# A change to a kernel

A Trainium2 kernel in Tile for eight cores. Each change is traced through the code before it is run; then its result is given, and at the end why.

## The inputs

From the reference program:

~~~python
kernel_name = 'mk_cond_seq_d1_seqx_r2_4bd396'
~~~

The reference program's inputs, by name, type and shape, before any split over the cores:

~~~text
x: bfloat16 [8, 1024, 512]
cond_1024: bfloat16 [8, 512]
L0_cond_Wqkv: bfloat16 [512, 1536]
L0_cond_Wproj: bfloat16 [512, 512]
L0_cond_bproj: bfloat16 [512]
L0_cond_W1: bfloat16 [512, 2048]
L0_cond_b1: bfloat16 [2048]
L0_cond_W2: bfloat16 [2048, 512]
L0_cond_b2: bfloat16 [512]
L0_cond_g1: bfloat16 [512]
L0_cond_be1: bfloat16 [512]
L0_cond_g2: bfloat16 [512]
L0_cond_be2: bfloat16 [512]
L0_cond_Wada: bfloat16 [512, 3072]
L0_cond_bada: bfloat16 [3072]
~~~

## The kernel

This version passes the check below.

~~~python
from concourse import mybir
import concourse.bass as bass
from concourse.masks import make_identity
from concourse.kernels.custom_comms.operand import DstId, remote_transfer
from concourse.libnrt import PhysicalAddress, get_dma_mask_from_physical, logical_to_physical_core_id
BF = mybir.dt.bfloat16
F32 = mybir.dt.float32
ACT = mybir.ActivationFunctionType
OP = mybir.AluOpType
P = 128
D = 512
T = 1024
NT = T // P
BLK = 256
NB = T // BLK
EPS = 1e-5
N_EARLY = 16
SCALE = 32 ** -0.5
GROUPS = [list(range(8))]
def input_shard_spec():
    r8 = ("core_a", "core_b", "hbm")
    return {"x": (r8, None, None), "cond_1024": (r8, None)}
def send_to_rank0(tc, every, y, out, engine):
    nc = tc.nc
    with tc.collective(replica_groups=GROUPS, shared_outs=[every], sems=1, alternate_barrier_sems=True) as cc:
        (recv,) = cc.sems
        for arm in tc.SwitchCoreId([mybir.EngineType.Pool, mybir.EngineType.SP], n=128):
            r = arm.logical % 8
            first = arm.logical - r
            me = int(arm) % 128
            if r == 0:
                inc = 0
                for q in range(1, 8):
                    src = logical_to_physical_core_id(first + q, arm.node_id_4)
                    inc += bin(get_dma_mask_from_physical(src, me)).count("1")
                nc.sync.dma_start(out=out[0], in_=y)
                cc.wait_entry_barrier(synchronizes=[every])
                cc.wait_inc(recv, inc, acquire=[every])
                nc.sync.dma_start(out=out[1:8].rearrange("r p f -> p r f"), in_=every)
            else:
                root = logical_to_physical_core_id(first, arm.node_id_4)
                pa = PhysicalAddress.from_phys(root, node_id=arm.node_id_4)
                cc.remote_dma_fused([remote_transfer(
                    dst_ids=[DstId(rid=pa.rid, pnc=pa.pnc)], dma_engine_mask=get_dma_mask_from_physical(me, root),
                    remote_sem=recv.sem, src=y, dst=every[:, r - 1])])
class Op:
    __slots__ = ("engs", "dur", "deps", "emit", "prio", "take", "give", "mode", "lat", "end", "left", "users", "name",
                 "pairs")
    def __init__(self, **k):
        for f in self.__slots__:
            setattr(self, f, k.get(f))
class Sched:
    MODE_SWITCH = 0.11
    def __init__(self):
        self.ops = []
        self.now = 0.0
        self.bank_free = [0.0] * 8
        self.bank_owner = [None] * 8
        self.limit = {}
        self.used = {}
    def op(self, engs, dur, deps, emit, prio, take=None, give=(), mode=None, lat=None, name="", at=None):
        if lat is None:
            lat = {"pe": 0.23, "act": 0.2, "dve": 0.17, "pool": 0.15, "dma": 0.0}[engs[0]]
        o = Op(engs=engs, dur=dur, deps=[d for d in deps if d is not None], emit=emit, prio=prio, take=take,
               give=list(give), mode=mode, lat=lat, name=name, users=[])
        if at is not None:
            o.end = at
        self.ops.append(o)
        return o
    def run(self):
        free = {"pe": 0.0, "act": 0.0, "dve": 0.0, "pool": 0.0}
        pending = []
        for n, o in enumerate(self.ops):
            if o.end is None:
                pending.append((o.prio, n, o))
        pending.sort(key=lambda z: z[:2])
        banks_of = {}
        mode = None
        t = 0.0
        events = sorted({o.end for o in self.ops if o.end is not None} | {0.0})
        import heapq
        heapq.heapify(events)
        queues = {e: [z for z in pending if e in z[2].engs] for e in free}
        todo = len(pending)
        self.t = 0.0
        while todo:
            assert events, [z[2].name for z in pending if z[2].end is None][:10]
            t = heapq.heappop(events)
            while events and events[0] <= t + 1e-9:
                heapq.heappop(events)
            self.now = t
            for e in ("act", "pe", "dve", "pool"):
                if free[e] > t + 1e-9:
                    continue
                q = queues[e]
                pick = None
                for i, (pr, n, o) in enumerate(q):
                    if o.end is not None:
                        continue
                    if any(d.end is None or d.end > t + 1e-9 for d in o.deps):
                        continue
                    if o.take:
                        tag, k = o.take
                        avail = [b for b in range(8) if self.bank_owner[b] is None and self.bank_free[b] <= t + 1e-9]
                        if len(avail) < k or self.used.get(tag, 0) + k > self.limit.get(tag, 8):
                            continue
                    pick = (i, o)
                    break
                if pick is None:
                    continue
                i, o = pick
                del q[i]
                if o.take:
                    tag, k = o.take
                    avail.sort(key=lambda b: self.bank_free[b])
                    got = avail[:k]
                    for b in got:
                        self.bank_owner[b] = o
                    banks_of[o] = got
                    self.used[tag] = self.used.get(tag, 0) + k
                dur = o.dur() if callable(o.dur) else o.dur
                if e == "pe":
                    if t < 14:
                        dur *= 1.5
                    if o.mode != mode:
                        dur += self.MODE_SWITCH
                    mode = o.mode
                free[e] = t + dur
                o.end = t + dur + o.lat
                heapq.heappush(events, free[e])
                heapq.heappush(events, o.end)
                for src, sel in o.give:
                    bl = banks_of[src]
                    for b in (bl if sel is None else [bl[sel]]):
                        self.bank_owner[b] = None
                        self.bank_free[b] = o.end
                        self.used[src.take[0]] -= 1
                o.emit(*( [banks_of[o]] if o.take else [] ), **({"eng": e} if len(o.engs) > 1 else {}))
                todo -= 1
                for qq in queues.values():
                    if qq is not q:
                        for k2, z in enumerate(qq):
                            if z[2] is o:
                                del qq[k2]
                                break
                heapq.heappush(events, t)
        self.t = max(free.values())
def kernel(tc, ins, outs):
    with tc.manual_schedule():
        _kernel(tc, ins, outs)
def _kernel(tc, ins, outs):
    nc = tc.nc
    pe, dve, act, pool, sp = nc.tensor, nc.vector, nc.scalar, nc.gpsimd, nc.sync
    W = {k[len("L0_cond_"):]: v for k, v in ins.items() if k.startswith("L0_cond_")}
    x_d, cond_d, out_d = ins["x"], ins["cond_1024"], outs[0]
    with (
        tc.sbuf_pool(name="const", bufs=1) as cp,
        tc.sbuf_pool(name="work", bufs=2) as wp,
        tc.psum_pool(name="ps", bufs=1) as pp,
    ):
        ident = cp.tile([P, P], BF, name="ident")
        make_identity(nc, ident[:])
        prm = cp.tile([52, P], BF, name="prm")
        xs = cp.tile([P, NT, D], BF, name="xs")
        wada_a = cp.tile([P, 4, 1024], BF, name="wada_a", tag="wada")
        wada_ga = cp.tile([P, 4, D], BF, name="wada_ga")
        wada_gm = cp.tile([P, 4, D], BF, name="wada_gm")
        wq = cp.tile([P, 4, D], BF, name="wq")
        wk = cp.tile([P, 4, D], BF, name="wk")
        wv = cp.tile([P, 4, D], BF, name="wv")
        wproj = cp.tile([P, 4, D], BF, name="wproj")
        w1 = cp.tile([P, 4, 2048], BF, name="w1")
        w2 = cp.tile([P, 16, D], BF, name="w2")
        rows = cp.tile([P, 4, D], BF, name="rows")
        def prow(v, lo, n):
            return v[lo * P:(lo + n) * P].rearrange("(n p) -> n p", p=P)
        bada = W["bada"]
        act.dma_start(out=prm[0:4, :], in_=cond_d[0].rearrange("(n p) -> n p", p=P))
        act.dma_start(out=prm[4:12, :], in_=prow(bada, 0, 8))
        act.dma_start(out=prm[12:16, :], in_=prow(W["g1"], 0, 4))
        act.dma_start(out=prm[16:20, :], in_=prow(W["be1"], 0, 4))
        xt = x_d[0].rearrange("(t p) d -> p t d", p=P)
        wa = W["Wada"].rearrange("(k p) n -> p k n", p=P)
        wqkv = W["Wqkv"].rearrange("(k p) n -> p k n", p=P)
        sp.dma_start(out=xs[:, 0:2], in_=xt[:, 0:2])
        sp.dma_start(out=wada_a[:], in_=wa[:, :, 0:1024])
        sp.dma_start(out=wk[:], in_=wqkv[:, :, 512:1024])
        sp.dma_start(out=wq[:], in_=wqkv[:, :, 0:512])
        sp.dma_start(out=wv[:], in_=wqkv[:, :, 1024:1536])
        sp.dma_start(out=xs[:, 2:8], in_=xt[:, 2:8])
        sp.dma_start(out=wada_ga[:], in_=wa[:, :, 1024:1536])
        sp.dma_start(out=wproj[:], in_=W["Wproj"].rearrange("(k p) n -> p k n", p=P))
        act.dma_start(out=prm[20:24, :], in_=prow(W["g2"], 0, 4))
        act.dma_start(out=prm[24:28, :], in_=prow(W["be2"], 0, 4))
        act.dma_start(out=prm[28:44, :], in_=prow(W["b1"], 0, 16))
        act.dma_start(out=prm[44:52, :], in_=prow(bada, 12, 8))
        sp.dma_start(out=w1[:], in_=W["W1"].rearrange("(k p) n -> p k n", p=P))
        sp.dma_start(out=wada_gm[:], in_=wa[:, :, 2560:3072])
        sp.dma_start(out=w2[:], in_=W["W2"].rearrange("(k p) n -> p k n", p=P))
        for i, r in enumerate((W["bproj"][:], W["b2"][:], bada[1024:1536], bada[2560:3072])):
            pool.dma_start(out=rows[:, i], in_=r.partition_broadcast(P))
        mhalf = cp.tile([P, 1], F32, name="mhalf")
        dve.memset(mhalf[:], -0.5)
        bank = [pp.tile([P, 512], F32, name=f"bank{i}") for i in range(8)]
        def b16(i):
            return bank[i][:].bitcast(BF).rearrange("p (f c) -> p f c", c=BLK)
        def b2(i):
            return bank[i][:].rearrange("p (m c) -> p m c", c=BLK)
        xn = [cp.tile([P, 2, D], BF, name=f"xn{i}") for i in range(2)]
        qT = cp.tile([P, 4, T], BF, name="qT")
        kT = cp.tile([P, 4, T], BF, name="kT")
        v = cp.tile([P, NT, 16, 33], BF, name="v")
        pool.memset(v[:, :, :, 32:33], 1.0)
        res = cp.tile([P, NT, D], F32, name="res")
        xm2T = cp.tile([P, 4, T], BF, name="xm2T")
        xmT = [cp.tile([P, 4, BLK], BF, name=f"xmT{i}") for i in range(2)]
        oT = [cp.tile([P, 4, BLK], BF, name=f"oT{i}") for i in range(2)]
        ot = [cp.tile([P, 2, D], BF, name=f"ot{i}") for i in range(2)]
        rlall = cp.tile([P, 16, 2, 4], F32, name="rlall")
        xn2 = [cp.tile([P, 2, D], BF, name=f"xn2_{i}") for i in range(2)]
        NPT = 5
        pts = [cp.tile([P, 4, 512], BF, name=f"pt{i}") for i in range(NPT)]
        hb = cp.tile([P, 16, 512], BF, name="hb")
        S = Sched()
        S.limit = {"pvl": 2, "f": 2, "s": 8}
        def arrive(us, nm):
            return S.op(("dma",), 0, [], None, 0, at=us, name=nm)
        LD = {k: arrive(t, k) for k, t in dict(prm=3.2, x0=3.3, wada=7.0, wk=9.0, wq=10.5, wv=12.0, x1=15.0, ga=17.0,
                                               wproj=19.0, prm2=8.0, rows=9.0, w1=26.0, gm=28.0, w2=35.0,
                                               wadam=38.0).items()}
        def o_ln(src, b, dst, deps, prio, war=[]):
            t0 = 2 * b
            st = wp.tile([P, 2, 6], F32, name="st", bufs=4)
            mv = wp.tile([P, 2, 2], F32, name="mv", bufs=4)
            rs = wp.tile([P, 2], F32, name="rs", bufs=4)
            ag = []
            for i in range(2):
                s_ = S.op(("dve",), .6, [deps[i]], lambda i=i: dve.bn_stats(out=st[:, i], in_=src[:, t0 + i]), prio)
                ag.append(S.op(("dve",), .08, [s_], lambda i=i: dve.bn_aggr(out=mv[:, i], in_=st[:, i]), prio))
            e = S.op(("dve",), .08, ag, lambda: dve.tensor_scalar(
                out=rs[:], in0=mv[:, :, 1], scalar1=EPS, scalar2=None, op0=OP.add), prio)
            r = S.op(("pool",), .4, [e], lambda: pool.tensor_tensor(
                out=rs[:], in0=rs[:], in1=mhalf[:].to_broadcast([P, 2]), op=OP.pow), prio)
            return [S.op(("dve",), .45, [r] + war, lambda i=i: dve.tensor_scalar(
                out=dst[:, i], in0=src[:, t0 + i], scalar1=mv[:, i, 0:1], scalar2=rs[:, i:i + 1],
                op0=OP.subtract, op1=OP.mult), prio) for i in range(2)]
        def o_transpose(src, dst, AB, deps, prio, engs):
            def em(bk):
                for i in range(2):
                    for f in range(4):
                        pe.transpose(b16(bk[0])[:, f, i * P:(i + 1) * P], src[:, i, f * P:(f + 1) * P], ident[:])
                box.append(bk[0])
            box = []
            tp = S.op(("pe",), .6, deps, em, prio, take=("f", 1), mode="F")
            out = []
            prev = []
            for f in range(4):
                def ev(f=f, eng=engs[0]):
                    A, B = AB()
                    i_ = b16(box[0])[:, f]
                    if eng == "act":
                        act.activation(out=dst[:, f], in_=i_, func=ACT.Identity, scale=A[:, f:f + 1], bias=B[:, f:f + 1])
                    else:
                        dve.tensor_scalar(out=dst[:, f], in0=i_, scalar1=A[:, f:f + 1], scalar2=B[:, f:f + 1],
                                          op0=OP.mult, op1=OP.add)
                out.append(S.op(engs, .45, [tp], ev, prio))
            S.op(("dve",), 0.0, out, lambda: None, prio, give=[(tp, None)], lat=0.0)
            return out
        cols = cp.tile([P, 52], F32, name="cols")
        th = cp.tile([P, 4], F32, name="th")
        ch = cp.tile([P, 4], F32, name="ch")
        sT = cp.tile([P, 4], BF, name="sT")
        sRep = cp.tile([P, 4, P], BF, name="sRep")
        def o_cols(lo, hi, n, deps, prio):
            box = []
            def em(bk):
                box.append(bk[0])
                pe.transpose(bank[bk[0]][:].bitcast(BF)[:, 0:n], prm[0:n, :], ident[0:n, 0:n])
            a = S.op(("pe",), .1, deps, em, prio, take=("f", 1), mode="F")
            return S.op(("dve",), .12, [a], lambda: dve.tensor_copy(
                out=cols[:, lo:hi], in_=bank[box[0]][:].bitcast(BF)[:, lo:hi]), prio, give=[(a, None)])
        c1 = o_cols(0, 20, 20, [LD["prm"]], 0)
        x1_ = S.op(("act",), .25, [c1], lambda: act.activation(
            out=th[:], in_=cols[:, 0:4], func=ACT.Tanh, scale=0.5), 0)
        x2_ = S.op(("dve",), .08, [c1], lambda: dve.tensor_scalar(
            out=ch[:], in0=cols[:, 0:4], scalar1=0.5, scalar2=None, op0=OP.mult), 0)
        o_sT = S.op(("dve",), .08, [x1_, x2_], lambda: dve.scalar_tensor_tensor(
            out=sT[:], in0=th[:], scalar=1.0, in1=ch[:], op0=OP.add, op1=OP.mult), 0)
        def em_rep():
            for k in range(4):
                dve.tensor_copy(out=sRep[:, k], in_=sT[:, k:k + 1].to_broadcast([P, P]))
        o_rep = S.op(("dve",), .6, [o_sT], em_rep, 3)
        def o_mod(wt_, c_bada, c_g, c_be, nm, deps, prio, then=None):
            box = []
            m = cp.tile([P, 8], F32, name=f"m{nm}")
            A = cp.tile([P, 4], F32, name=f"A{nm}")
            B = cp.tile([P, 4], F32, name=f"B{nm}")
            def em(bk):
                box.append(bk[0])
                wt = wt_()
                for j in range(8):
                    for k in range(4):
                        pe.matmul(bank[bk[0]][:, j:j + 1], lhsT=wt[:, k, j * P:(j + 1) * P], rhs=sT[:, k:k + 1],
                                  start=(k == 0), stop=(k == 3))
            a = S.op(("pe",), 1.2, deps, em, prio, take=("f", 1), mode="F")
            def em2():
                dve.tensor_tensor(out=m[:], in0=bank[box[0]][:, 0:8], in1=cols[:, c_bada:c_bada + 8], op=OP.add)
                dve.scalar_tensor_tensor(out=A[:], in0=m[:, 4:8], scalar=1.0, in1=cols[:, c_g:c_g + 4],
                                         op0=OP.add, op1=OP.mult)
                dve.scalar_tensor_tensor(out=B[:], in0=m[:, 4:8], scalar=1.0, in1=cols[:, c_be:c_be + 4],
                                         op0=OP.add, op1=OP.mult)
                dve.tensor_tensor(out=B[:], in0=B[:], in1=m[:, 0:4], op=OP.add)
                if then:
                    then()
            return S.op(("dve",), .7, [a], em2, prio, give=[(a, None)]), (A, B)
        late = []
        def load_m():
            late.append(cp.tile([P, 4, 1024], BF, name="wada_m", tag="wada"))
            sp.dma_start(out=late[0][:], in_=wa[:, :, 1536:2560])
        om1, AB1 = o_mod(lambda: wada_a, 4, 12, 16, "1", [o_sT, LD["wada"]], 0, load_m)
        c2 = o_cols(20, 52, 52, [LD["prm2"], c1], 4)
        om2, AB2 = o_mod(lambda: late[0], 44, 20, 24, "2", [o_sT, LD["wadam"], c2], 8)
        gate = [cp.tile([P, D], BF, name=f"gate{i}") for i in range(2)]
        gb = [cp.tile([P, D], BF, name=f"gb{i}") for i in range(2)]
        def o_gate(wt, n, deps, prio):
            box = []
            def em(bk):
                box.append(bk[0])
                for k in range(4):
                    pe.matmul(bank[bk[0]][:], lhsT=sRep[:, k], rhs=wt[:, k], start=(k == 0), stop=(k == 3))
            a = S.op(("pe",), 1.05, deps, em, prio, take=("f", 1), mode="F")
            g = S.op(("dve",), .6, [a, LD["rows"]], lambda: dve.tensor_tensor(
                out=gate[n][:], in0=bank[box[0]][:], in1=rows[:, 2 + n], op=OP.add), prio, give=[(a, None)])
            h = S.op(("dve",), .34, [g], lambda: dve.tensor_tensor(
                out=gb[n][:], in0=gate[n][:], in1=rows[:, n], op=OP.mult), prio)
            return g, h
        oga, ogba = o_gate(wada_ga, 0, [o_rep, LD["ga"]], 6)
        ogm, ogbm = o_gate(wada_gm, 1, [o_rep, LD["gm"]], 7)
        o_wproj = [S.op(("dve",), .34, [oga, LD["wproj"]], lambda k=k: dve.tensor_tensor(
            out=wproj[:, k], in0=wproj[:, k], in1=gate[0][:], op=OP.mult), 6.5) for k in range(4)]
        o_w2 = [S.op(("pool",), 1.15, [ogm, LD["w2"]], lambda k=k: pool.tensor_tensor(
            out=w2[:, k], in0=w2[:, k], in1=gate[1][:], op=OP.mult), 30) for k in range(16)]
        o_res = [S.op(("pool",), 1.15, [ogba, LD["x1"]], lambda t=t: pool.tensor_tensor(
            out=res[:, t], in0=xs[:, t], in1=gb[0][:], op=OP.add), 20 + t) for t in range(NT)]
        QKV = {}
        def evac(out, in_, eng):
            if eng == "act":
                act.copy(out=out, in_=in_)
            else:
                dve.tensor_copy(out=out, in_=in_)
        xm_users = {}
        xn_users = {}
        def o_qkv(b):
            pr = 2 + b * .1
            ln = o_ln(xs, b, xn[b % 2], [LD["x0"] if b == 0 else LD["x1"]] * 2, 0 if b == 0 else 1.5 + b, xn_users.get(b - 2, []))
            xt_ = xmT[b % 2]
            engs = ("act", "dve")
            xm = o_transpose(xn[b % 2], xt_, lambda: AB1, ln + [om1] + xm_users.get(b - 2, []), pr, engs)
            xn_users[b] = xm
            qk = {}
            users = []
            for half in range(2):
                for wt, dst, nm in ((wk, kT, "wk"), (wq, qT, "wq")):
                    box = []
                    def em(bk, box=box, wt=wt, half=half, xt_=xt_):
                        box.append(bk[0])
                        emm(0, box, wt, half, xt_)
                    def emm(m, box, wt, half, xt_):
                        g = half * 2 + m
                        for k in range(4):
                            pe.matmul(b2(box[0])[:, m], lhsT=wt[:, k, g * P:(g + 1) * P], rhs=xt_[:, k],
                                      start=(k == 0), stop=(k == 3))
                    a = S.op(("pe",), .53, xm + [LD[nm]], em, pr, take=("f", 1), mode="F")
                    a2 = S.op(("pe",), .53, [a], lambda box=box, wt=wt, half=half, xt_=xt_: emm(1, box, wt, half, xt_),
                              pr - .05, mode="F")
                    a.lat = 0
                    e = S.op(engs, .6, [a2], lambda eng=engs[0], box=box, dst=dst, half=half: evac(
                        dst[:, half * 2:half * 2 + 2, b * BLK:(b + 1) * BLK], b2(box[0]), eng), pr, give=[(a, None)])
                    qk[(nm, half)] = e
                    users += [a, a2]
            vv = []
            for i in range(2):
                box = []
                def emv(h, box, i, xt_):
                    for k in (2 * h, 2 * h + 1):
                        pe.matmul(bank[box[0]][:], lhsT=xt_[:, k, i * P:(i + 1) * P], rhs=wv[:, k],
                                  start=(k == 0), stop=(k == 3))
                def em(bk, box=box, i=i, xt_=xt_):
                    box.append(bk[0])
                    emv(0, box, i, xt_)
                a = S.op(("pe",), .53, xm + [LD["wv"]], em, pr, take=("f", 1), mode="F")
                a.lat = 0
                a2 = S.op(("pe",), .53, [a], lambda box=box, i=i, xt_=xt_: emv(1, box, i, xt_), pr - .05, mode="F")
                vv.append(S.op(engs, .6, [a2], lambda eng=engs[0], box=box, i=i: evac(
                    v[:, 2 * b + i, :, 0:32], bank[box[0]][:].rearrange("p (h d) -> p h d", d=32), eng),
                    pr, give=[(a, None)]))
                users += [a, a2]
            xm_users[b] = users
            QKV[b] = (qk, vv)
        for b in range(NB):
            o_qkv(b)
        steps = [(b, g, s) for b in range(NB) for g in range(4) for s in range(b + 1)]
        pt_users = {}
        all_exp = []
        o_oT = {}
        oT_users = {}
        ot_users = {}
        acc_box = {}
        def pieces(b, s):
            if s == 0:
                return [(2 * b, 0, 0, BLK), (2 * b + 1, P, BLK, P)]
            return [(2 * s - 2, 0, 0, BLK), (2 * s - 1, 0, BLK, BLK)]
        def acc_view(b, g):
            return bank[acc_box[(b, g)][0]][:, 0:264].rearrange("p (t j c) -> p t j c", t=2, j=4)
        prev_pv = None
        prev_S = None
        for si, st in enumerate(steps):
            b, g, s = st
            n = 384 if s == 0 else 512
            pt = pts[si % NPT]
            half = g // 2
            kdeps = [QKV[bb][0][("wk", half)] for bb in range(b + 1)] + [QKV[b][0][("wq", half)]]
            box = []
            def emS(bk, box=box, b=b, g=g, s=s):
                box.extend(bk)
                for (kt, q0, c0, w) in pieces(b, s):
                    for j in range(4):
                        r = slice(32 * j, 32 * j + 32)
                        pe.matmul(bank[bk[j]][:, c0:c0 + w], lhsT=kT[r, g, kt * P:(kt + 1) * P],
                                  rhs=qT[r, g, b * BLK + q0:b * BLK + q0 + w],
                                  start=True, stop=True, skip_group_check=True)
            o_s = S.op(("pe",), n * .000514 + .02, kdeps + [prev_S], emS, .5 + si * .001, take=("s", 4), mode="R",
                       name=f"S{st}")
            prev_S = o_s
            ex = []
            for j in range(4):
                ex.append(S.op(("act",), .05 + n / 1200, [o_s] + pt_users.get(si - NPT, []),
                               lambda j=j, pt=pt, n=n, box=box: act.activation(
                                   out=pt[:, j, 0:n], in_=bank[box[j]][:, 0:n], func=ACT.Exp, scale=SCALE),
                               .5 + si * .001, give=[(o_s, j)], name=f"E{st}{j}"))
            all_exp.append(ex[-1])
            ready = ex
            if s == 0:
                ready = []
                for hh in range(2):
                    def emk(hh=hh, pt=pt):
                        dg = pt[:, 2 * hh:2 * hh + 2].rearrange("p h (a c) -> p (h a) c", c=BLK)[:, :, 0:P]
                        pool.affine_select(out=dg, in_=dg, pattern=[[0, 4], [1, P]], channel_multiplier=-1,
                                           base=0, compare_op=OP.is_ge, fill=0.0)
                    ready.append(S.op(("pool",), .6, ex[2 * hh:2 * hh + 2], emk, .5))
            if s == 0:
                acc_box[(b, g)] = []
            def emPV(bk=None, b=b, g=g, s=s, pt=pt):
                if bk is not None:
                    acc_box[(b, g)].append(bk[0])
                acc = acc_view(b, g)
                for i, (kt, q0, c0, w) in enumerate(pieces(b, s)):
                    for qt in range(q0 // P, 2):
                        for j in range(4):
                            pe.matmul(acc[:, qt, j], lhsT=pt[:, j, c0 + qt * P - q0:c0 + qt * P - q0 + P],
                                      rhs=v[:, kt, 4 * g + j], start=(s == 0 and i == 0 and qt == 0 and j == 0),
                                      stop=(s == b and i == 1 and qt == 1 and j == 3), skip_group_check=True)
            vdeps = [e for bb in range(b + 1) for e in QKV[bb][1]]
            o_pv = S.op(("pe",), (12 if s == 0 else 16) * .026, ready + vdeps + [prev_pv], emPV, .8 + si * .001,
                        take=("pvl", 1) if s == 0 else None, mode="F", name=f"PV{st}")
            if s == 0:
                first_pv = o_pv
            prev_pv = o_pv
            pt_users[si] = [o_pv]
            if s == b:
                r = S.op(("dve",), .12, [o_pv], lambda b=b, g=g: dve.reciprocal(
                    out=rlall[:, 4 * b + g], in_=acc_view(b, g)[:, :, :, 32]), 1)
                def em_o(b=b, g=g):
                    dve.tensor_tensor(out=ot[b % 2][:, :, g * P:(g + 1) * P].rearrange("p t (j d) -> p t j d", d=32),
                                      in0=acc_view(b, g)[:, :, :, 0:32],
                                      in1=rlall[:, 4 * b + g].unsqueeze(3).to_broadcast([P, 2, 4, 32]), op=OP.mult)
                o_oT[(b, g)] = S.op(("dve",), .34, [r] + ot_users.get(b - 2, []), em_o, 1, give=[(first_pv, None)])
            if s == b and g == 3:
                pr = 10 + b
                x1s = []
                oT_users[b] = []
                tbox = []
                def em_t(bk, b=b, tbox=tbox):
                    tbox.append(bk[0])
                    for i in range(2):
                        for f in range(4):
                            pe.transpose(b16(bk[0])[:, f, i * P:(i + 1) * P], ot[b % 2][:, i, f * P:(f + 1) * P], ident[:])
                o_t = S.op(("pe",), .55, [o_oT[(b, gg)] for gg in range(4)], em_t, pr, take=("f", 1), mode="F")
                ot_users[b] = [o_t]
                o_te = [S.op(("act", "dve"), .5, [o_t] + oT_users.get(b - 2, []), lambda eng, b=b, h=h, tbox=tbox: evac(
                    oT[b % 2][:, 2 * h:2 * h + 2], b16(tbox[0])[:, 2 * h:2 * h + 2], eng), pr) for h in range(2)]
                S.op(("dve",), 0.0, o_te, lambda: None, pr, give=[(o_t, None)], lat=0.0)
                for i in range(2):
                    t = 2 * b + i
                    bx = []
                    def emp(h, bx, i, b=b):
                        for gg in (2 * h, 2 * h + 1):
                            pe.matmul(bank[bx[0]][:], lhsT=oT[b % 2][:, gg, i * P:(i + 1) * P], rhs=wproj[:, gg],
                                      start=(gg == 0), stop=(gg == 3))
                    def emp0(bk, bx=bx, i=i, emp=emp):
                        bx.append(bk[0])
                        emp(0, bx, i)
                    a = S.op(("pe",), .53, o_te + o_wproj, emp0, pr, take=("f", 1), mode="F")
                    a.lat = 0
                    a2 = S.op(("pe",), .53, [a], lambda bx=bx, i=i, emp=emp: emp(1, bx, i), pr - .5, mode="F")
                    oT_users[b] += [a, a2]
                    x1s.append(S.op(("dve",), .6, [a2, o_res[t]], lambda bx=bx, t=t: dve.tensor_tensor(
                        out=res[:, t], in0=bank[bx[0]][:], in1=res[:, t], op=OP.add), pr, give=[(a, None)]))
                xx = xn2[b % 2]
                ln = o_ln(res, b, xx, x1s, pr)
                for i in range(2):
                    t = 2 * b + i
                    o_res.append(S.op(("pool",), 1.15, [ogbm] + ln, lambda t=t: pool.tensor_tensor(
                        out=res[:, t], in0=res[:, t], in1=gb[1][:], op=OP.add), 40))
                QKV[("m", b)] = o_transpose(xx, xm2T[:, :, b * BLK:(b + 1) * BLK], lambda: AB2, ln + [om2], pr, ("dve",))
        r2 = o_res[NT:]
        last_exp = all_exp[-1]
        gates_ = [last_exp]
        hb_users = []
        for c in range(2):
            h_ready = []
            for n in range(16):
                box = []
                stash = []
                def em(bk, box=box, n=n, c=c, stash=stash):
                    box.append(bk[0])
                    for k in range(4):
                        pe.matmul(bank[bk[0]][:], lhsT=w1[:, k, n * P:(n + 1) * P], rhs=xm2T[:, k, c * 512:(c + 1) * 512],
                                  start=(k == 0), stop=(k == 3))
                early = c == 0 and n < N_EARLY
                a = S.op(("pe",), 1.06, QKV[("m", 2 * c)] + QKV[("m", 2 * c + 1)] + [LD["w1"]] + ([] if early else gates_), em,
                         50 + 40 * c + n, take=("f", 1), mode="F", name=f"W1{c}{n}")
                if early:
                    d_ = S.op(("dve",), .65, [a, c2] + hb_users, lambda n=n, box=box: dve.tensor_scalar(
                        out=hb[:, n], in0=bank[box[0]][:], scalar1=cols[:, 28 + n:29 + n], scalar2=None, op0=OP.add),
                        50 + n, give=[(a, None)])
                    h_ready.append(S.op(("act",), .55, [d_] + gates_, lambda n=n: act.activation(
                        out=hb[:, n], in_=hb[:, n], func=ACT.Gelu), 50 + n))
                else:
                    h_ready.append(S.op(("act",), .57, [a, c2] + hb_users, lambda n=n, box=box: act.activation(
                        out=hb[:, n], in_=bank[box[0]][:], func=ACT.Gelu, bias=cols[:, 28 + n:29 + n]),
                        50 + 40 * c + n, give=[(a, None)]))
            users = []
            for i in range(4):
                t = 4 * c + i
                box = []
                prev = None
                for q in range(4):
                    def em(bk=None, box=box, i=i, q=q):
                        if bk is not None:
                            box.append(bk[0])
                        for n in range(4 * q, 4 * q + 4):
                            pe.matmul(bank[box[0]][:], lhsT=hb[:, n, i * P:(i + 1) * P], rhs=w2[:, n],
                                      start=(n == 0), stop=(n == 15))
                    a = S.op(("pe",), 1.06, h_ready[4 * q:4 * q + 4] + o_w2[4 * q:4 * q + 4] + [prev], em,
                             70 + 40 * c + i - (.5 if q else 0), take=("f", 1) if q == 0 else None, mode="F", lat=0 if q < 3 else None)
                    if q == 0:
                        a0 = a
                    prev = a
                    users.append(a)
                def em_y(t=t, box=box):
                    y = wp.tile([P, D], BF, name="y", bufs=3)
                    dve.tensor_tensor(out=y[:], in0=bank[box[0]][:], in1=res[:, t], op=OP.add)
                    every = wp.tile([P, 7, D], BF, name="every", bufs=2)
                    send_to_rank0(tc, every[:], y[:], out_d[:, t * P:(t + 1) * P, :], sp)
                S.op(("dve",), .6, [prev, r2[t]], em_y, 70 + 40 * c + i, give=[(a0, None)])
            hb_users = users
        S.run()
~~~

## The check

Each version is built for the chip and then run in the instruction-level simulator with its race detector on. The run must end, and the outputs must be finite and agree with the reference within bounds. A version can fail by a data race, a semaphore race, a deadlock, NaN or inf, wrong values, a read of memory that it has not written, or a refusal by the build. The simulator fills memory that was never written with NaN and refuses most reads of bytes that still belong to an earlier tile. Tile gives a tile its slot at its first write; tiles of one tag take their slots in the order in which the code first writes them, while other ready work may be reordered; a deadlock over slots is found when the kernel is built. The race detector takes semaphore waits and drains, with what follows from them, as order. Queue order serves between TensorE's matmuls and transposes, except in the row-tile case below; on another engine it does not order a compute instruction's write after an earlier compute instruction's read, whatever the distance. It also counts as data races, when nothing orders them, two engines on one PSUM bank and 32-partition quadrant, reads included; two matmuls from different row tiles of one tiling mode into one bank and quadrant; and two Pool instructions in which different Q7 cores both read or both write the same 16 partitions, the cores being counted from each operand's start partition. A wait on an engine's compute instruction covers its earlier compute instructions. Most reads of SBUF or PSUM bytes last written under another tensor's name are refused, padding included.

## Change 1, to the kernel above

~~~diff
--- before.py
+++ after.py
@@ -20,7 +20,7 @@
 def input_shard_spec():
     r8 = ("core_a", "core_b", "hbm")
     return {"x": (r8, None, None), "cond_1024": (r8, None)}
-def send_to_rank0(tc, every, y, out, engine):
+def send_to_rank0(tc, every, y, out):
     nc = tc.nc
     with tc.collective(replica_groups=GROUPS, shared_outs=[every], sems=1, alternate_barrier_sems=True) as cc:
         (recv,) = cc.sems
@@ -338,8 +338,6 @@
         ogm, ogbm = o_gate(wada_gm, 1, [o_rep, LD["gm"]], 7)
         o_wproj = [S.op(("dve",), .34, [oga, LD["wproj"]], lambda k=k: dve.tensor_tensor(
             out=wproj[:, k], in0=wproj[:, k], in1=gate[0][:], op=OP.mult), 6.5) for k in range(4)]
-        o_w2 = [S.op(("pool",), 1.15, [ogm, LD["w2"]], lambda k=k: pool.tensor_tensor(
-            out=w2[:, k], in0=w2[:, k], in1=gate[1][:], op=OP.mult), 30) for k in range(16)]
         o_res = [S.op(("pool",), 1.15, [ogba, LD["x1"]], lambda t=t: pool.tensor_tensor(
             out=res[:, t], in0=xs[:, t], in1=gb[0][:], op=OP.add), 20 + t) for t in range(NT)]
         QKV = {}
@@ -543,26 +541,32 @@
             users = []
             for i in range(4):
                 t = 4 * c + i
-                box = []
-                prev = None
-                for q in range(4):
-                    def em(bk=None, box=box, i=i, q=q):
-                        if bk is not None:
-                            box.append(bk[0])
-                        for n in range(4 * q, 4 * q + 4):
-                            pe.matmul(bank[box[0]][:], lhsT=hb[:, n, i * P:(i + 1) * P], rhs=w2[:, n],
-                                      start=(n == 0), stop=(n == 15))
-                    a = S.op(("pe",), 1.06, h_ready[4 * q:4 * q + 4] + o_w2[4 * q:4 * q + 4] + [prev], em,
-                             70 + 40 * c + i - (.5 if q else 0), take=("f", 1) if q == 0 else None, mode="F", lat=0 if q < 3 else None)
-                    if q == 0:
-                        a0 = a
-                    prev = a
-                    users.append(a)
-                def em_y(t=t, box=box):
-                    y = wp.tile([P, D], BF, name="y", bufs=3)
-                    dve.tensor_tensor(out=y[:], in0=bank[box[0]][:], in1=res[:, t], op=OP.add)
-                    every = wp.tile([P, 7, D], BF, name="every", bufs=2)
-                    send_to_rank0(tc, every[:], y[:], out_d[:, t * P:(t + 1) * P, :], sp)
-                S.op(("dve",), .6, [prev, r2[t]], em_y, 70 + 40 * c + i, give=[(a0, None)])
+                cuts = [(0, 512)] if t < NT - 1 else [(0, 256), (256, 512)]
+                for lo, hi in cuts:
+                    box = []
+                    prev = None
+                    for q in range(4):
+                        def em(bk=None, box=box, i=i, q=q, lo=lo, hi=hi):
+                            if bk is not None:
+                                box.append(bk[0])
+                            for n in range(4 * q, 4 * q + 4):
+                                pe.matmul(bank[box[0]][:, 0:hi - lo], lhsT=hb[:, n, i * P:(i + 1) * P],
+                                          rhs=w2[:, n, lo:hi], start=(n == 0), stop=(n == 15))
+                        a = S.op(("pe",), 1.06 * (hi - lo) / 512, h_ready[4 * q:4 * q + 4] + [LD["w2"], prev], em,
+                                 70 + 40 * c + i + lo * .001 - (.2 if q else 0), take=("f", 1) if q == 0 else None, mode="F",
+                                 lat=0 if q < 3 else None)
+                        if q == 0:
+                            a0 = a
+                        prev = a
+                        users.append(a)
+                    def em_y(t=t, box=box, lo=lo, hi=hi):
+                        n = hi - lo
+                        z = wp.tile([P, n], F32, name=f"z{n}", bufs=2)
+                        y = wp.tile([P, n], BF, name=f"y{n}", bufs=3 if n == 512 else 2)
+                        dve.tensor_tensor(out=z[:], in0=bank[box[0]][:, 0:n], in1=gate[1][:, lo:hi], op=OP.mult)
+                        dve.tensor_tensor(out=y[:], in0=z[:], in1=res[:, t, lo:hi], op=OP.add)
+                        every = wp.tile([P, 7, n], BF, name=f"every{n}", bufs=2)
+                        send_to_rank0(tc, every[:], y[:], out_d[:, t * P:(t + 1) * P, lo:hi])
+                    S.op(("dve",), 1.2 * (hi - lo) / 512, [prev, r2[t], ogm], em_y, 70 + 40 * c + i, give=[(a0, None)])
             hb_users = users
         S.run()
~~~

### Trace

**Step 1. The hunks, in order.**
- `send_to_rank0(tc, every, y, out)` drops the parameter `engine`. The body is otherwise untouched.
- The list `o_w2` goes: 16 Pool multiplies of `w2[:, k]` by `gate[1]`, in place.
- The W2 loop gains `cuts`: one cut `(0, 512)` for t = 0..6, and two of 256 columns for t = 7. Each cut takes its own bank of tag "f".
- The W2 matmuls write `bank[...][:, 0:hi - lo]` and read `w2[:, n, lo:hi]`. Their dependency on `o_w2` becomes `LD["w2"]`.
- `em_y` multiplies PSUM by `gate[1][:, lo:hi]` into a new fp32 tile `z`, then adds `res`. The pool tags are now z512, z256, y512, y256, every512 and every256, in place of y and every.
- The DVE op of a cut gets duration `1.2 * (hi - lo) / 512` and depends on `ogm`.

**Step 2. The parameter.** Is an argument left over? The only call is now `send_to_rank0(tc, every[:], y[:], out_d[...])`, with four arguments for four names. The body uses `nc.sync`, never `engine`. Nothing dangles.

**Step 3. The removed multiply.** Does the algebra hold? Before, h @ (w2·gate) scaled column d of w2 by gate[d]. Now (h @ w2)·gate[d] is formed after the sum. `gate[1]` comes from `sRep`, which repeats sT over 128 columns, so every partition holds the same row and the per-partition multiply uses the right values. The bias b2·gate is already in `gb[1]`, added to `res` by the second group of `o_res`. Nothing is scaled twice. One bf16 rounding of w2 disappears. The name `o_w2` stood only in its definition and in the old W2 loop, and both are gone.

**Step 4. Matmuls, first, middle and last trip.**
- t = 0: lo = 0, hi = 512, so the output is 512 fp32 columns, one whole bank, with start at n = 0 and stop at n = 15.
- t = 3 is the same in chunk c = 0.
- t = 7: cut (0, 256), then cut (256, 512). Each has its own `box` and its own take of one "f" bank, and `S.limit["f"]` is 2.

Could the second cut's `start=True` clear the first's bits? The skill's PSUM page says a first matmul clears its whole 2 KiB bank over the written quadrants. The cuts either own different banks or follow one another through `give=[(a0, None)]`, so no two open groups meet. The closures bind `lo`, `hi` and `box` as defaults, and `a0` is evaluated inside the loop.

**Step 5. Can the scheduler stall?** For t = 7 the first cut has priority 70 + 40 + 3 for q = 0 and 0.2 less for later q; the second adds 0.256. If both cuts hold the two "f" banks, each still needs only its own later q ops, which take no bank. The final DVE op then gives the bank back. All the listed dependencies receive an end time, so the list drains.

**Step 6. The new DVE operands.** `z` is fp32 in SBUF, `in0` is PSUM and `in1` is `gate[1]` in SBUF: one PSUM tensor input, which is legal. The second add reads z and res, both in SBUF and both starting at partition 0. `z` is written in full over n columns before it is read, and Tile places the wait for that same-engine read after write. `gate[1]` is written by `ogm`, now listed in the deps.

**Step 7. The collectives.** There are now nine. For the half cuts, `every` is [128, 7, 256] and `out[1:8]` rearranges to [128, 7, 256]; `every[:, r - 1]` is [128, 256], as is `y`. The semaphore count `inc` depends on engine masks, not size. The shapes agree. Two slots of each `every` tag are used; for every256 the two collectives use one slot each.

**Step 8. Space.** Do the new tags fit? Without `offset=`, every slot of every tag needs its own bytes, padded to 32 per partition. The constant pool, in bytes per partition:
- ident and prm: 512
- xs 8192 and wada 8192: running 16896
- wada_ga, wada_gm, wq, wk, wv, wproj: 6 × 4096 = 24576, running 41472
- w1 and w2: 32768, running 74240
- rows 4096 and the xn pair 4096: running 82432
- qT and kT 16384, v 8448: running 107264
- res 16384 and xm2T 8192: running 131840
- the xmT, oT and ot pairs: 12288, running 144128
- rlall 512 and the xn2 pair 4096: running 148736
- pts 5 × 4096 = 20480: running 169216
- hb 16384: running 185600
- gate and gb pairs: 4096, running 189696
- sRep 1024, cols 224, th, ch, sT and mhalf 128, the six small m/A/B tiles 192: running 191264

The work pool's st, mv and rs, four slots each, come to 256 + 128 + 128 = 512, giving 191776. That is shared by both versions.

**Step 9. The work pool before and after.** Before: y 3 × 1024 = 3072 and every 2 × 7168 = 14336, so 191776 + 17408 = 209184. The skill's SBUF page gives 224 KiB active less 16 KiB of descriptor scratch, about 208 KiB or 212992 bytes. The passing code fits with 3808 to spare, which agrees with its having passed.

After: y512 and every512 repeat those 17408 bytes. New are:
- z512: 2 × 2048 = 4096
- z256: 2 × 1024 = 2048
- y256: 2 × 512 = 1024
- every256: 2 × 3584 = 7168

The sum is 14336, so the total is 223520. That exceeds 212992 by 10528.

**Step 10. Could something release room?** `o_w2` removal frees no tile: `w2` stays, read directly. The tag "wada" is already shared in both versions. The 256-wide tiles have tags of their own through `name=f"every{n}"`, `f"z{n}"` and `f"y{n}"`, so they do not share the 512-wide slots. z512 alone, at 4096, is already more than the 3808 left. Only if the builder granted the whole 224 KiB (229376) would it fit, and kernel code issuing `pool.dma_start` uses the descriptor scratch.

**Step 11. Weighing.** Dataflow, banks, scheduling and collectives all close. The space total does not: 223520 against 212992. This fault is certain under the stated usable size and is met at build, before any simulated instruction. The forecast is that the build refuses the kernel for lack of SBUF space. The remaining doubt is the exact size that the builder allows.

Verdict before the run: the build refuses it (chance of passing: 24 in 100).

### Result

The version was refused by the build.

~~~text
ValueError: Not enough space for pool "work" with 31.5 kb per partition, max_allocated=0 in MemoryType.SB. There was 21.0625 kb per partition left
Pool allocated at kernel.py:180
~~~

## Trying a fix

Steps 9 and 10 found this fault. The message's 31.5 kb is their work pool: 512 + 17408 + 14336 = 32256 bytes. Its 21.0625 kb left is 21568, 160 fewer than step 8's constants leave. Sharing the `y` and `every` slots between widths and one `z` slot must bring the pool under it.

~~~diff
--- before.py
+++ after.py
@@ -562,9 +562,9 @@
                     def em_y(t=t, box=box, lo=lo, hi=hi):
                         n = hi - lo
-                        z = wp.tile([P, n], F32, name=f"z{n}", bufs=2)
-                        y = wp.tile([P, n], BF, name=f"y{n}", bufs=3 if n == 512 else 2)
+                        z = wp.tile([P, n], F32, name="z", tag="z", bufs=1)
+                        y = wp.tile([P, n], BF, name="y", tag="y", bufs=3)
                         dve.tensor_tensor(out=z[:], in0=bank[box[0]][:, 0:n], in1=gate[1][:, lo:hi], op=OP.mult)
                         dve.tensor_tensor(out=y[:], in0=z[:], in1=res[:, t, lo:hi], op=OP.add)
-                        every = wp.tile([P, 7, n], BF, name=f"every{n}", bufs=2)
+                        every = wp.tile([P, 7, n], BF, name="every", tag="every", bufs=2)
                         send_to_rank0(tc, every[:], y[:], out_d[:, t * P:(t + 1) * P, lo:hi])
                     S.op(("dve",), 1.2 * (hi - lo) / 512, [prev, r2[t], ogm], em_y, 70 + 40 * c + i, give=[(a0, None)])
~~~

Each shared slot takes its widest tile: 512 + 3072 + 14336 + 2048 = 19968 bytes, under 21568 by 1600. A second `z` slot would need 22016 and not fit. The single slot only makes the next multiply wait for the previous add on the same engine. The new risk is a half-width `every` in a slot that held a full-width one, across collectives; the entry barrier and Tile's slot waits should cover it. A pass is likely. Chance of passing: 82 in 100.

The patched version passed the check.

The pass confirms that the pool fits once the widths share slots, and that the last two collectives pass with a half-width `every` on a shared slot; the patched version was not run on a chip. The patch cures the fault for the check and keeps the change's two cuts and late gate multiply. It gives up the second `z` slot, so each multiply must wait for the previous add, which reads `z`. Its changed lines were not tested apart.

## Why change 1 failed

The rule comes from the message: a pool must fit in what the earlier pool leaves per partition. The skill's SBUF page gives the nearby figure of about 208 KiB usable. Before the change, one `y` tag and one `every` tag held the work pool at 512 + 17408 = 17920 bytes, which fitted, and there was no `z`.

On a chip. The build refuses this version, so no program exists and nothing reaches a chip.

The trace in hindsight. Step 9 decided it: its 14336 added bytes are what pushed the work pool over.

False numbers:
- Step 9, "with 3808 to spare": 21568 − 17920 = 3648.
- Step 9, "exceeds 212992 by 10528": the message's shortfall is 32256 − 21568 = 10688. Both differ by 160 bytes, whose source is not printed.
- Step 10, "more than the 3808 left": 3648 were left.
- Step 10, "Only if the builder granted the whole 224 KiB": the trace's own total, 223520, would fit under a smaller grant too.

Step 10's conclusion holds: `z512` alone at two slots, 4096 bytes, was already too much. The result settles step 11's doubt as far as the work pool goes: the builder left it 21568 bytes. The refused build never reached the simulator; the patched version did, and its pass bears out the conclusions of the dataflow, bank and collective steps, with the slots of `y`, `every` and `z` shared.

To carry over. When a change adds tags to a pool, add up bytes × bufs for every new tag against the room left, since without `offset=` tiles of one tag do not reuse another tag's slots, even when they are only narrower versions of its tiles.
